# A change to a kernel

A Trainium2 kernel in raw Bass. Each change is traced through the code before it is run; then its result is given, and at the end why.

## The inputs

The reference program's inputs, by name, type and shape:

~~~text
dense_ctx: float32 [1024, 16]
ids: int32 [1024, 39]
tbl_0: float32 [125000, 16]
tbl_1: float32 [1000, 16]
tbl_2: float32 [1250, 16]
tbl_3: float32 [12500, 16]
tbl_4: float32 [1000, 16]
tbl_5: float32 [12500, 16]
tbl_6: float32 [125000, 16]
tbl_7: float32 [1000, 16]
tbl_8: float32 [125000, 16]
tbl_9: float32 [125000, 16]
tbl_10: float32 [12500, 16]
tbl_11: float32 [12500, 16]
tbl_12: float32 [1000, 16]
tbl_13: float32 [125000, 16]
tbl_14: float32 [1250, 16]
tbl_15: float32 [1250, 16]
tbl_16: float32 [12500, 16]
tbl_17: float32 [125000, 16]
tbl_18: float32 [125000, 16]
tbl_19: float32 [1250, 16]
tbl_20: float32 [1000, 16]
tbl_21: float32 [12500, 16]
tbl_22: float32 [125000, 16]
tbl_23: float32 [1250, 16]
tbl_24: float32 [12500, 16]
tbl_25: float32 [125000, 16]
tbl_26: float32 [12500, 16]
tbl_27: float32 [1000, 16]
tbl_28: float32 [1000, 16]
tbl_29: float32 [125000, 16]
tbl_30: float32 [1250, 16]
tbl_31: float32 [12500, 16]
tbl_32: float32 [125000, 16]
tbl_33: float32 [1250, 16]
tbl_34: float32 [1250, 16]
tbl_35: float32 [12500, 16]
tbl_36: float32 [1250, 16]
tbl_37: float32 [1250, 16]
tbl_38: float32 [125000, 16]
W_top1: float32 [272, 512]
b_top1: float32 [512]
W_top2: float32 [512, 256]
b_top2: float32 [256]
W_top3: float32 [256, 1]
L0_rec_W0: float32 [1521, 128]
L0_rec_W1: float32 [2496, 128]
L0_rec_W2: float32 [2496, 128]
L0_rec_b0: float32 [128]
L0_rec_b1: float32 [128]
L0_rec_b2: float32 [128]
~~~

## The kernel

This version passes the check below. Parts that the changes do not touch are left out, as marked.

~~~python
from contextlib import ExitStack
import concourse.bass as bass
from concourse import mybir
F32 = mybir.dt.float32
F32R = mybir.dt.float32r
I32 = mybir.dt.int32
U32 = mybir.dt.uint32
ALU = mybir.AluOpType
ACT = mybir.ActivationFunctionType
AX = mybir.AxisListType
P = 128
B, F, D, L = 1024, 39, 16, 128
H = L // 2
Q = H // 2
NB = B // P
DQ = 4
N = DQ * P
STEPS = B * D // N
PER_B = D // DQ
K = 3
R0 = K * F
T0 = 7
R0_LAST = 2 * F
XR = F + T0 * K - 1
XW = F + T0 * K - 2
NQ = 9
DN = 16
M1, M2 = 512, 256
KINDS = "GPGFFGPGFF" + "FGFGPFGFGF" + "FGFF"
UNITS = len(KINDS)
A_END, C_END = 10, 20
FIRST, LAST = -3, STEPS - 1
NZ, NH, NL = 8, 4, 4
IN_PSUM = range(1, STEPS - 1)
HALF = 2
LAST_AT, SPREAD_AT, COPY_AT = 4, 3, 7
LATE_A, LATE_C = (3, 8), (12, 19)
LATE = LATE_C + LATE_A
LATE_FROM = 25
POOL_FROM = 11
def present(r, u):
    if u < A_END:
        return -1 <= r <= STEPS - 2
    if u < C_END:
        return 0 <= r <= STEPS - 1
    return -3 <= r <= STEPS - 4
def kind(r, u):
    if ((r >= LATE_FROM and u in LATE_C) or (r > LATE_FROM and u in LATE_A)):
        return "G"
    k = KINDS[u]
    if k == "P":
        return "P" if r in IN_PSUM else "D"
    return "D" if k == "G" and (r < 0 or (r == 0 and u < POOL_FROM)) else k
def fresh(r):
    return (r + 3) % PER_B == 0
def lag(r):
    return 1 if r < 0 else 4
ORDER = [(r, u) for r in range(FIRST, LAST + 1) for u in range(UNITS) if present(r, u)]
NUM = {ru: g for g, ru in enumerate(ORDER)}
SPLIT = [ru for ru in ORDER if kind(*ru) != "F"]
SNUM = {ru: n for n, ru in enumerate(SPLIT)}
POOL_LO = {ru: n for n, ru in enumerate(ru for ru in SPLIT if kind(*ru) == "G")}
DVE_LO = {ru: n for n, ru in enumerate(ru for ru in SPLIT if kind(*ru) in "DP")}
HALVES = {ru: n for n, ru in enumerate(ru for ru in SPLIT if kind(*ru) == "P")}
IN_Z = [ru for ru in ORDER if kind(*ru) != "P"]
ZNUM = {ru: n for n, ru in enumerate(IN_Z)}
def z_slot(r, u):
    return ZNUM[r, u] % NZ
def z_before(r, u):
    n = ZNUM[r, u] - NZ
    return IN_Z[n] if n >= 0 else None
def behind(r, u, n):
    ru = ORDER[NUM[r, u] - n] if NUM[r, u] >= n else None
    return ru if ru in HALVES else None
def ring_before(r, u, ring):
    n = SNUM[r, u] - ring
    return SPLIT[n] if n >= 0 else None
def rows0(t):
    return R0 if t < T0 - 1 else R0_LAST
def runs(units):
    found = []
    for u in units:
        if found and (len(found[-1]) == 1 or u - found[-1][-1] == found[-1][-1] - found[-1][-2]):
            found[-1].append(u)
        else:
            found.append([u])
    return found
PAIRED = [u for u in range(UNITS) if u not in (A_END - 1, A_END) and u < C_END]
SPLIT_RUNS = [runs([u for u in PAIRED if (u < A_END) == (w == 0) and KINDS[u] != "F"]) for w in range(2)]
FULL_RUNS = [runs([u for u in PAIRED if (u < A_END) == (w == 0) and KINDS[u] == "F"]) for w in range(2)]
FIRST_FIELDS = 32
BESIDE = [(r, u) for r in (-2, -1) for u in range(UNITS) if present(r, u) for _ in range(2)]
GATHERED = (0, 11, 22, 32, F)
WARM = 7
def cin_tower(nc, dense, ids, tables, w_top1, b_top1, w_top2, b_top2, w_top3, w0, w1, w2, b0, b1, b2, out):
    xT = nc.dram_tensor("xT", [STEPS, XR, N], F32, kind="Internal").ap()
    w0_cols = nc.dram_tensor("w0_cols", [F, XW, L], F32, kind="Internal").ap()
    w0_rows = nc.dram_tensor("w0_rows", [XW, F, L], F32, kind="Internal").ap()
    with ExitStack() as ctx:
        def sb(name, shape, dt=F32):
            return ctx.enter_context(nc.sbuf_tensor(name, shape, dt))
        def sem(name):
            return ctx.enter_context(nc.semaphore(name))
        curY = ctx.enter_context(nc.psum_tensor("curY", [P, N], F32))
        curMM = ctx.enter_context(nc.psum_tensor("curM", [P, 2 * N], F32))
        curM = [curMM[:, 0:N], curMM[:, N:2 * N]]
        h1 = ctx.enter_context(nc.psum_tensor("h1", [P, 2 * N], F32))
        h2 = ctx.enter_context(nc.psum_tensor("h2", [P, 2 * N], F32))
        xk = ctx.enter_context(nc.psum_tensor("xk", [P, N], F32))
        ident = sb("ident", [P, P])
        idx = [sb(f"idx{i}", [P, F], I32) for i in range(2)]
        emb = [sb(f"emb{i}", [P, K * F * D]) for i in range(2)]
        xc = [sb(f"xc{i}", [F, N]) for i in range(2)]
        xs = sb("xs", [P, T0 * N])
        xr = [sb(f"xr{i}", [P, NQ * N]) for i in range(2)]
        xq = [sb(f"xq{i}", [P, 2 * N]) for i in range(2)]
        z = sb("z", [P, NZ, 2 * N])
        zh = sb("zh", [P, NH, 2 * N], F32R)
        zl = sb("zl", [P, NL, 2 * N], F32R)
        direct = [sb(f"direct{i}", [P, N]) for i in range(2)]
        last = sb("last", [P, N])
        zq = sb("zq", [P, 2, P, PER_B])
        zs = sb("zs", [P, 2, B])
        dT = sb("dT", [7 * DN, B])
        bias0 = sb("bias0", [P, 1])
        bias1 = sb("bias1", [P, 1])
        bias2 = sb("bias2", [P, 1])
        bt1 = sb("bt1", [P, M1 // P])
        bt2 = sb("bt2", [P, M2 // P])
        wt3 = sb("wt3", [P, M2 // P])
        nf = KINDS.count("F")
        wf = sb("wf", [P, nf, 2, L])
        wh = sb("wh", [P, UNITS - nf, 2, L], F32R)
        wl = sb("wl", [P, UNITS - nf, 2, L], F32R)
        wh_late = sb("wh_late", [P, len(LATE), 2, L], F32R)
        wl_late = sb("wl_late", [P, len(LATE), 2, L], F32R)
        def full_at(u):
            return KINDS[:u].count("F")
        def split_at(u):
            return u - full_at(u)
        stage0 = xs[:, 0:T0 * L].rearrange("p (t l) -> p t l", l=L)
        stage0r = xs[:, T0 * L:2 * T0 * L].rearrange("p (t l) -> p t l", l=L)
        stage1 = xr[0][:, 0:20 * L].rearrange("p (t l) -> p t l", l=L)
        stage2 = xr[1][:, 0:20 * L].rearrange("p (t l) -> p t l", l=L)
        wrapped = xr[1][0:F, 20 * L:20 * L + XR]
        picks = xr[1][0:R0, 21 * L:21 * L + T0 * R0].rearrange("p (t m) -> p t m", m=R0)
        x0 = xr[1][0:R0, 28 * L:28 * L + N]
        dn = z[:, 0, 0:NB * DN].rearrange("p (j c) -> p j c", c=DN)
        dn7 = z[:, 1, 0:NB * 7 * DN].rearrange("p (j g c) -> p j g c", g=7, c=DN)
        def staged(w, u):
            stage, at = (stage1, 2 * u) if w == 0 else (stage2, 2 * (u - A_END))
            return stage[:, at:at + 2, :]
        def staged_run(w, run):
            at = run[0] - w * A_END
            step = run[1] - run[0] if len(run) > 1 else 1
            pairs = (stage1, stage2)[w].rearrange("p (u a) l -> p u a l", a=2)
            return pairs[:, at:at + step * (len(run) - 1) + 1:step, :, :]
        def rows_of(u, a):
            if u >= C_END:
                return slice(0, rows0(2 * (u - C_END) + a))
            if (u, a) == (A_END - 1, 1):
                return slice(H, P)
            if (u, a) == (A_END, 1):
                return slice(0, H)
            return slice(0, P)
        def tiles_of(u):
            return 1 if u == UNITS - 1 else 2
        SPLIT0 = [u for u in range(C_END, UNITS) if KINDS[u] != "F"]
        HI_OPS = LO_OPS = len(SPLIT_RUNS[0]) + len(SPLIT_RUNS[1]) + len(SPLIT0)
        FULL_OPS = len(FULL_RUNS[0]) + len(FULL_RUNS[1]) + 4 + UNITS - C_END - len(SPLIT0)
        def split_rows(u):
            return R0 if u >= C_END else P
        CA, CB, CC = slice(0, N), slice(N, B - P), slice(B - P, B)
# ... lines 174 to 210 left out
        z_used = sem("z_used")
        z_second = sem("z_second")
        hi_second = sem("hi_second")
        lo_first = sem("lo_first")
# ... lines 215 to 238 left out
        def bank(r, layer):
            if r < 0:
                return curY if layer == 0 and r != -2 else curM[r == -2]
            return curM[(r + (layer - 1) % 3) % 2]
        def l0_bank(s):
            return bank(s - 3, 0)
        def xk_bank(s):
            return {1: h2[:, 0:N], 2: h2[:, N:2 * N]}.get(s, xk[:, :])
        def pick_banks(p):
            return (h1, curMM)[p % 2]
        TOP_BANKS = h1[:, 0:N], h1[:, N:2 * N], curY[:, :], xk[:, :], curM[1]
        def top_bank(i):
            return TOP_BANKS[i % 4 if i < 8 else 4 if i in (8, 13) else i - 9]
        def end_bank(i):
            return (h1[:, 0:N], h1[:, N:2 * N], curY[:, :], xk[:, :])[i]
        def top_cols(i):
            second = 4 <= i < 8 or 10 <= i < 12 or i == 13
            return (CB, B - P - N) if second else (CA, N)
        @block.gpsimd
        def _(pool):
            def load_ids(b, slot):
                pool.dma_start(idx[slot][:, :], ids[bass.ds(b * P, P), :]).then_inc(idx_loaded[slot], 16)
            def gather(f, slot, done):
                nc.gpsimd.indirect_dma_start(
                    out=emb[slot][:, f * D:(f + 1) * D], out_offset=None, in_=tables[f],
                    in_offset=bass.IndirectOffsetOnAxis(ap=idx[slot][:, f:f + 1].bitcast(U32), axis=0),
                ).then_inc(done, 16)
            def subtract(r, u):
                n = split_rows(u)
                before = ring_before(r, u, NL)
                if before is not None:
                    pool.wait_ge(z_used, NUM[before] + 1)
                pool.wait_ge(hi_ready, SNUM[r, u] + 1)
                nc.gpsimd.tensor_tensor(zl[0:n, SNUM[r, u] % NL, :], z[0:n, z_slot(r, u), :],
                                        zh[0:n, SNUM[r, u] % NH, :], ALU.subtract).then_inc(lo_pool, 1)
            def weight_lo_late(n):
                pool.wait_ge(w_hi, HI_OPS + n + 1)
                nc.gpsimd.tensor_tensor(wl_late[:, n, :, :], wf[:, full_at(LATE[n]), :, :], wh_late[:, n, :, :],
                                        ALU.subtract).then_inc(w_lo, 1)
            def round_(r):
                b = (r + 7) // 4
                part = (r + 7) % 4
                gathers = list(range(GATHERED[part], GATHERED[part + 1])) if 1 <= r <= 24 else []
                if r == 0:
                    b, gathers = 1, list(range(len(BESIDE), F))
                if gathers and r % 8 == 1:
                    pool.wait_ge(gathered_first, 16 * FIRST_FIELDS)
                    pool.wait_ge(gathered[0], 16 * (F - FIRST_FIELDS) + 16 * F * (r // 8))
                    load_ids(2 + 2 * (r // 8), 0)
                if gathers and r > 0 and part == 0:
                    pool.wait_ge(turned, 4 * (b - 1))
                    pool.nop(nofuse=True)
                spread = [u for u in range(UNITS) if present(r, u)]
                over = 15 if part == 3 else len(spread) - 2
                f = 0
                for n, u in enumerate(spread):
                    if kind(r, u) == "G":
                        subtract(r, u)
                    if r == LATE_FROM and 2 <= u < 2 + len(LATE):
                        weight_lo_late(u - 2)
                    if gathers and r > 0 and n == 2 and part == 0:
                        pool.wait_ge(idx_loaded[b % 2], 16 * (b // 2))
                        pool.nop(nofuse=True)
                    while f < len(gathers) and (n - 2) * len(gathers) >= f * over and n >= 2:
                        gather(gathers[f], b % 2, gathered[b % 2])
                        f += 1
                while f < len(gathers):
                    gather(gathers[f], b % 2, gathered[b % 2])
                    f += 1
                if r in (4, 12, 20):
                    pool.wait_ge(gathered[1], 16 * F + 16 * F * (r // 8))
                    load_ids(3 + 2 * (r // 8), 1)
            nc.gpsimd.memset(ident[:], 1.0).then_inc(ident_zeroed, 1)
            pool.wait_ge(ident_zeroed, 1)
            nc.gpsimd.affine_select(out=ident[:], in_=ident[:], compare_op=ALU.is_equal, fill=0.0, base=0,
                                    pattern=[[-1, P]], channel_multiplier=1).then_inc(ident_ready, 1)
            pool.wait_ge(first_idx_loaded[0], 16)
            for f in range(F):
                gather(f, 0, gathered_first if f < FIRST_FIELDS else gathered[0])
            pool.wait_ge(first_idx_loaded[1], 16)
            for f, ru in enumerate(BESIDE):
                pool.wait_ge(z_ready, NUM[ru] + 1)
                gather(f, 1, gathered[1])
            round_(0)
            for r in range(1, LAST + 1):
                round_(r)
        @block.sync
        def _(sp):
            def write_x(t, slot, x=None):
                x = xc[slot] if x is None else x
                to = xT[bass.ds(t, 1), :, :].rearrange("o f c -> (o f) c")
                sp.dma_start(to[0:F, :], x[0:F, :]).then_inc(xT_written[slot], 16)
                sp.dma_start(to[F:XR, :], x[0:XR - F, :]).then_inc(xT_written[slot], 16)
            def load_xs(t, p):
                for k in (0, 2, 1) if p < 3 else (0, 1):
                    nt = 2 if p < 3 else 1
                    src = bass.AP(xT.tensor, (t * XR + k + 2 * p * K) * N, [[N, F], [K * N, nt], [1, N]])
                    sp.dma_start(xs[k * F:(k + 1) * F, 2 * p * N:(2 * p + nt) * N].rearrange("p (t c) -> p t c", c=N),
                                 src).then_inc(xs_loaded[p], 16)
            def load_xr(t, slot, k):
                for a in (0, 2, 1, 3):
                    src = bass.AP(xT.tensor, (t * XR + 12 * k + a) * N, [[0, Q], [4 * N, 3], [1, N]])
                    sp.dma_start(xr[slot][a * Q:(a + 1) * Q, 3 * k * N:3 * (k + 1) * N].rearrange("p (q c) -> p q c", c=N),
                                 src).then_inc(xr_loaded[slot][k], 16)
            def load_xq(t, slot):
                for a in range(2):
                    src = bass.AP(xT.tensor, (t * XR + 4 * NQ + a) * N, [[0, H], [(2 - a) * N, 2], [1, N]])
                    sp.dma_start(xq[slot][a * H:(a + 1) * H, :].rearrange("p (q c) -> p q c", c=N),
                                 src).then_inc(xq_loaded[slot], 16)
            def round_(r):
                t = r + 3
                if t < STEPS:
                    sp.wait_ge(xc_copied, t + 1)
                    sp.nop(nofuse=True)
                    write_x(t, t % 2)
                    sp.wait_ge(xT_written[t % 2], 32 * (t // 2 + 1))
                    sp.nop(nofuse=True)
                    for p in range(4):
                        sp.wait_ge(z_ready, NUM[r - 1, C_END + p] + 1)
                        sp.nop(nofuse=True)
                        load_xs(t, p)
                t = r + 2
                if t < STEPS:
                    sp.wait_ge(z_ready, NUM[r, A_END] + 1)
                    sp.nop(nofuse=True)
                    load_xq(t, t % 2)
                    for k in range(3):
                        sp.wait_ge(z_ready, NUM[r, A_END + 3 * k + 3] + 1)
                        sp.nop(nofuse=True)
                        load_xr(t, t % 2, k)
            sp.dma_start(idx[0][:, :], ids[0:P, :]).then_inc(first_idx_loaded[0], 16)
            sp.dma_start(idx[1][:, :], ids[P:2 * P, :]).then_inc(first_idx_loaded[1], 16)
            w0v = w0.rearrange("(f g) l -> f g l", f=F)
            sp.dma_start(w0_cols[:, 0:F, :], w0v).then_inc(w0_copied, 16)
            sp.dma_start(w0_cols[:, F:XW, :], w0v[:, 0:XW - F, :]).then_inc(w0_copied, 16)
            sp.dma_start(w0_rows[0:F, :, :], w0v).then_inc(w0_copied, 16)
            sp.dma_start(w0_rows[F:XW, :, :], w0v[0:XW - F, :, :]).then_inc(w0_copied, 16)
            for w, stage, lay, half, done in ((w1, stage1, 0, H, w1_loaded), (w2, stage2, 2, 0, w2_loaded)):
                pairs = stage[:, lay:lay + 18, :].rearrange("p (q a) l -> p q a l", a=2)
                for a in range(2):
                    for i in (0, 2, 1, 3):
                        src = bass.AP(w.tensor, (i * H + Q * ((i + a) % 2)) * L, [[L, Q], [4 * H * L, NQ], [1, L]])
                        sp.dma_start(pairs[i * Q:(i + 1) * Q, :, a, :], src).then_inc(done, 16)
                at = (18 + lay) % 20
                sp.dma_start(stage[:, at, :], w[4 * NQ * H:4 * NQ * H + P, :]).then_inc(done, 16)
                sp.dma_start(stage[half:half + H, at + 1, :], w[4 * NQ * H + P:F * H, :]).then_inc(done, 16)
            sp.wait_ge(w0_copied, 64)
            sp.wait_ge(w0_zeroed, 1)
            for k in range(K):
                nt = T0 if k < 2 else T0 - 1
                src = bass.AP(w0_cols.tensor, k * L, [[(XW + 1) * L, F], [K * L, nt], [1, L]])
                sp.dma_start(stage0[k * F:(k + 1) * F, 0:nt, :], src).then_inc(w0_loaded, 16)
                t = 1 if k == 0 else 0
                src = bass.AP(w0_rows.tensor, (K * t + k) * F * L, [[(F + 1) * L, F], [K * F * L, nt - t], [1, L]])
                sp.dma_start(stage0r[k * F:(k + 1) * F, t:nt, :], src).then_inc(w0_loaded, 16)
            sp.dma_start(dn, dense.rearrange("(j p) c -> p j c", p=P)).then_inc(dense_loaded, 16)
            with nc.allow_non_contiguous_dma(reason="a few small columns"):
                sp.dma_start(bias0[:, :], b0.rearrange("(l o) -> l o", o=1)).then_inc(small_loaded, 16)
                sp.dma_start(bias1[:, :], b1.rearrange("(l o) -> l o", o=1)).then_inc(small_loaded, 16)
                sp.dma_start(bias2[:, :], b2.rearrange("(l o) -> l o", o=1)).then_inc(small_loaded, 16)
                sp.dma_start(bt1[:, :], b_top1.rearrange("(m p) -> p m", p=P)).then_inc(small_loaded, 16)
                sp.dma_start(bt2[:, :], b_top2.rearrange("(m p) -> p m", p=P)).then_inc(small_loaded, 16)
                sp.dma_start(wt3[:, :], w_top3.rearrange("(m p) o -> p (m o)", p=P)).then_inc(small_loaded, 16)
            sp.wait_ge(xc_copied, 1)
            write_x(0, 0, x0)
            sp.wait_ge(xc_copied, 2)
            write_x(1, 1)
            sp.wait_ge(w_hi, HI_OPS)
            sp.wait_ge(w_lo, LO_OPS)
            sp.wait_ge(w_full, FULL_OPS)
            sp.wait_ge(xT_written[1], 32)
            for p in range(4):
                load_xs(1, p)
            sp.wait_ge(xT_written[0], 32)
            load_xr(0, 0, 0)
            sp.wait_ge(xc_copied, 3)
            write_x(2, 0)
            for k in range(1, 3):
                load_xr(0, 0, k)
            load_xq(0, 0)
            sp.wait_ge(xT_written[0], 64)
            for p in range(4):
                sp.wait_ge(z_ready, NUM[-2, C_END + p] + 1)
                load_xs(2, p)
            sp.wait_ge(picked, 4)
            for k in range(3):
                load_xr(1, 1, k)
            load_xq(1, 1)
            round_(0)
            for r in range(1, LAST + 1):
                if r == STEPS - 3:
                    sp.wait_ge(z_ready, NUM[STEPS - 4, UNITS - 1] + 1)
                    sp.dma_start(wAB, w_top1[0:2 * P, :].rearrange("(k p) m -> p k m", p=P)).then_inc(top_loaded, 16)
                    sp.dma_start(wt2, w_top2.rearrange("(k p) m -> p k m", p=P)).then_inc(top_loaded, 16)
                    for m in range(M1 // P):
                        sp.dma_start(wC[m * Q:m * Q + DN, :], w_top1[2 * P:2 * P + DN, m * P:(m + 1) * P]).then_inc(top_loaded, 16)
                round_(r)
            outv = out.rearrange("b o -> o b")
            sp.wait_ge(top_read, 13)
            sp.dma_start(outv[:, CA], y).then_inc(out_written, 16)
            sp.wait_ge(out_written, 16)
            sp.wait_ge(top_read, 14)
            sp.wait_ge(end_read, 7)
            sp.dma_start(outv[:, N:B], direct[0][0:1, :]).then_inc(out_written, 16)
            sp.wait_ge(out_written, 32)
        @block.vector
        def _(dve):
            def weight_full(w, run):
                n = len(run)
                nc.vector.tensor_copy(wf[:, full_at(run[0]):full_at(run[0]) + n, :, :],
                                      staged_run(w, run)).then_inc(w_full, 1)
            def weight_lo(w, run):
                n, at = len(run), split_at(run[0])
                nc.vector.tensor_tensor(wl[:, at:at + n, :, :], staged_run(w, run), wh[:, at:at + n, :, :],
                                        ALU.subtract).then_inc(w_lo, 1)
            nc.vector.memset(stage0r[0:F, 0, :], 0.0).then_inc(w0_zeroed, 1)
            nc.vector.memset(ones[:, :], 1.0).then_inc(ones_ready, 1)
            done = 0
            for w, loaded in enumerate((w1_loaded, w2_loaded)):
                dve.wait_ge(loaded, 16 * 10)
                for run in FULL_RUNS[w]:
                    weight_full(w, run)
                u = A_END - 1 + w
                for a in range(2):
                    rows = rows_of(u, a)
                    nc.vector.tensor_copy(wf[rows, full_at(u), a, :], staged(w, u)[rows, a, :]).then_inc(w_full, 1)
                for run in SPLIT_RUNS[w]:
                    done += 1
                    dve.wait_ge(w_hi, done)
                    weight_lo(w, run)
            dve.wait_ge(w0_loaded, 16 * 2 * K)
            dve.wait_ge(w0_zeroed, 1)
            for u in sorted(range(C_END, UNITS), key=lambda u: KINDS[u] == "F"):
                n, t, nt = rows0(2 * (u - C_END)), 2 * (u - C_END), tiles_of(u)
                to = wf[0:n, full_at(u), 0:nt, :] if KINDS[u] == "F" else stage0[0:n, t:t + nt, :]
                nc.vector.tensor_tensor(to, stage0[0:n, t:t + nt, :], stage0r[0:n, t:t + nt, :],
                                        ALU.add).then_inc(w_full if KINDS[u] == "F" else w0_summed, 1)
            for u in range(C_END, UNITS):
                if KINDS[u] != "F":
                    done += 1
                    dve.wait_ge(w_hi, done)
# ... lines 480 to 491 left out
            def z_free(r, u):
                before = z_before(r, u)
                if before is not None and kind(*before) == "G":
                    dve.wait_ge(lo_pool, POOL_LO[before] + 1)
                if before is not None and kind(*before) == "D":
                    dve.wait_ge(lo_dve, DVE_LO[before] + 1)
                if before is not None and kind(*before) == "F":
                    dve.wait_ge(z_used, NUM[before] + 1)
            def pair(x, h, slot):
                return nc.vector.tensor_tensor(z[:, slot, :].rearrange("p (a n) -> p a n", a=2), x, h, ALU.mult)
# ... lines 502 to 515 left out
            def product2(r, u):
                s = r
                if u == A_END:
                    dve.wait_ge(read1, 7 * (s + 1))
                z_free(r, u)
                if u == A_END:
                    pair(xq[s % 2][:, :].rearrange("p (a n) -> p a n", a=2),
                         h2[:, 0:N].unsqueeze(1).to_broadcast([P, 2, N]), z_slot(r, u)).then_inc(z_ready, 1)
                else:
                    q = u - A_END - 1
                    x = xr[s % 2][:, q * N:(q + 1) * N].unsqueeze(1).to_broadcast([P, 2, N])
                    pair(x, h2[:, :].rearrange("p (a n) -> p a n", a=2), z_slot(r, u)).then_inc(z_ready, 1)
            def product0(r, u):
                s = r + 3
                if u == C_END:
                    dve.wait_ge(turned, s + 1)
                p = u - C_END
                each = 48 if p < 3 else 32
                t = 2 * (u - C_END)
                n, nt = rows0(t), tiles_of(u)
                if s == 0:
                    dve.wait_ge(xc_copied, 1)
                    dve.wait_ge(picked, p + 1)
                    z_free(r, u)
                    x = x0[0:n, :].unsqueeze(1).to_broadcast([n, nt, N])
                    nc.vector.tensor_tensor(z[0:n, z_slot(r, u), 0:nt * N].rearrange("p (a c) -> p a c", a=nt), x,
                                            pick_banks(p)[0:n, 0:nt * N].rearrange("p (a c) -> p a c", a=nt),
                                            ALU.mult).then_inc(z_ready, 1)
                    return
                dve.wait_ge(xs_loaded[p], each * s)
                z_free(r, u)
                x = xk_bank(s)[0:n, :].rearrange("p (d b) -> p b d", d=DQ).unsqueeze(1).to_broadcast([n, nt, P, DQ])
                nc.vector.tensor_tensor(
                    z[0:n, z_slot(r, u), 0:nt * N].rearrange("p (a b d) -> p a b d", a=nt, d=DQ), x,
                    xs[0:n, t * N:(t + nt) * N].rearrange("p (a b d) -> p a b d", a=nt, d=DQ),
                    ALU.mult).then_inc(z_ready, 1)
            def product_half(r, u, a):
                done = z_ready if a == 0 else z_second
                if a == 0 and HALVES[r, u] > 0:
                    dve.wait_ge(lo_dve, DVE_LO[r, u])
                if a == 1:
                    dve.wait_ge(lo_first, HALVES[r, u] + 1)
                s, q, h = (r + 1, u, h1) if u < A_END else (r, u - A_END - 1, h2)
                if u < A_END and u % 3 == 0:
                    dve.wait_ge(xr_loaded[s % 2][u // 3], 64 * (s // 2 + 1))
                nc.vector.tensor_tensor(curY[:, :], xr[s % 2][:, q * N:(q + 1) * N], h[:, a * N:(a + 1) * N],
                                        ALU.mult).then_inc(done, 1)
            def subtract_half(r, u, a):
                before = ring_before(r, u, NL)
                if before is not None:
                    dve.wait_ge(z_used, NUM[before] + 1)
                if a == 0:
                    dve.wait_ge(hi_ready, SNUM[r, u] + 1)
                else:
                    dve.wait_ge(hi_second, HALVES[r, u] + 1)
                cols = slice(a * N, (a + 1) * N)
                nc.vector.tensor_tensor(zl[:, SNUM[r, u] % NL, cols], curY[:, :], zh[:, SNUM[r, u] % NH, cols],
                                        ALU.subtract).then_inc(lo_dve if a == 1 else lo_first, 1)
            def subtract(r, u):
                n = split_rows(u)
                before = ring_before(r, u, NL)
                if before is not None:
                    dve.wait_ge(z_used, NUM[before] + 1)
                dve.wait_ge(hi_ready, SNUM[r, u] + 1)
                nc.vector.tensor_tensor(zl[0:n, SNUM[r, u] % NL, :], z[0:n, z_slot(r, u), :],
                                        zh[0:n, SNUM[r, u] % NH, :], ALU.subtract).then_inc(lo_dve, 1)
            def sum_d(src, w, s, done, whole, b):
                nc.vector.tensor_reduce(zq[:, w, :, s % PER_B], src[:, :].rearrange("p (b d) -> p b d", d=DQ),
                                        AX.X, ALU.add).then_inc(done, 1)
                if s % PER_B == PER_B - 1:
                    dve.wait_ge(done, s + 1)
                    nc.vector.tensor_reduce(zs[:, w, bass.ds(b * P, P)], zq[:, w, :, :], AX.X, ALU.add).then_inc(whole, 1)
            def sum_direct(s):
                dve.wait_ge(read0, 7 * (s + 1))
                dve.wait_ge(read1, 7 * (s + 1))
                if s >= PER_B and s % PER_B == 0:
                    dve.wait_ge(allA, s // PER_B)
                sum_d(direct[s % 2], 0, s, sumA, allA, s // PER_B)
            def sum_last(s):
                dve.wait_ge(read2, s + 1)
                if s >= PER_B and s % PER_B == 0:
                    dve.wait_ge(allB, s // PER_B)
                sum_d(last, 1, s, sumB, allB, s // PER_B)
            def weigh_top(g):
                (first, second), n = (hid2B, B - P - N) if g else (hid2A, N)
                dve.wait_ge(top_read, 12 if g else 10)
                nc.vector.tensor_scalar(first[:, 0:n], first[:, 0:n], wt3[:, 0:1], None, ALU.mult).then_inc(top_weighted, 1)
                dve.wait_ge(top_weighted, g + 1)
                nc.vector.scalar_tensor_tensor(first[:, 0:n], second[:, 0:n], wt3[:, 1:2], first[:, 0:n],
                                               ALU.mult, ALU.add).then_inc(top_sum, 1)
            def round_(r):
                for u in range(UNITS):
                    if not present(r, u):
                        continue
                    second, finished = behind(r, u, HALF), behind(r, u, 2 * HALF)
                    if finished:
                        subtract_half(*finished, 1)
                    if second:
                        subtract_half(*second, 0)
                        product_half(*second, 1)
                    if kind(r, u) == "P":
                        product_half(r, u, 0)
                    elif u < A_END:
                        product1(r, u)
                    elif u < C_END:
                        product2(r, u)
                    else:
                        product0(r, u)
                    if u == 3 and r >= 0:
                        sum_direct(r)
                    if u == 13 and r >= 1:
                        sum_last(r - 1)
                    if u == A_END + NZ - 1 and r == LAST:
                        weigh_top(0)
                        weigh_top(1)
                    for back in (1, 4):
                        lo = ORDER[NUM[r, u] - back] if NUM[r, u] >= back else None
                        if lo is not None and lag(lo[0]) == back and kind(*lo) == "D":
                            subtract(*lo)
            for r in range(FIRST, 1):
                round_(r)
            for r in range(1, LAST):
                round_(r)
            sum_direct(LAST)
            round_(LAST)
            sum_last(LAST)
        @block.scalar
        def _(act):
            for w, loaded in enumerate((w1_loaded, w2_loaded)):
                act.wait_ge(loaded, 16 * 10)
                for run in SPLIT_RUNS[w]:
                    n, at = len(run), split_at(run[0])
                    nc.scalar.activation(wh[:, at:at + n, :, :], staged_run(w, run), ACT.Copy).then_inc(w_hi, 1)
            for n, u in enumerate(SPLIT0):
                act.wait_ge(w0_summed, n + 1)
                nc.scalar.activation(wh[0:R0, split_at(u), :, :], stage0[0:R0, 2 * (u - C_END):2 * (u - C_END) + 2, :],
                                     ACT.Copy).then_inc(w_hi, 1)
            act.wait_ge(dense_loaded, 16)
            nc.scalar.activation(dn7, dn.unsqueeze(2).to_broadcast([P, NB, 7, DN]), ACT.Copy).then_inc(dense_spread, 1)
            act.wait_ge(dense_turned, 1)
            nc.scalar.activation(dT[:, 0:N], curY[0:7 * DN, :], ACT.Copy).then_inc(dense_copied, 1)
            nc.scalar.activation(dT[:, N:B], curM[1][0:7 * DN, :], ACT.Copy).then_inc(dense_copied, 1)
            def hi_half(r, u, a):
                if a == 0:
                    act.wait_ge(z_ready, NUM[r, u] + 1)
                else:
                    act.wait_ge(z_second, HALVES[r, u] + 1)
                before = ring_before(r, u, NH)
                if before is not None:
                    act.wait_ge(z_used, NUM[before] + 1)
                nc.scalar.activation(zh[:, SNUM[r, u] % NH, a * N:(a + 1) * N], curY[:, :],
                                     ACT.Copy).then_inc(hi_ready if a == 0 else hi_second, 1)
            def hi(r, u):
                second = behind(r, u, HALF)
                if second:
                    hi_half(*second, 1)
                if kind(r, u) == "P":
                    hi_half(r, u, 0)
                elif kind(r, u) != "F":
                    n = split_rows(u)
                    act.wait_ge(z_ready, NUM[r, u] + 1)
                    before = ring_before(r, u, NH)
                    if before is not None:
                        act.wait_ge(z_used, NUM[before] + 1)
                    nc.scalar.activation(zh[0:n, SNUM[r, u] % NH, :], z[0:n, z_slot(r, u), :],
                                         ACT.Copy).then_inc(hi_ready, 1)
            def copy_first_emb():
                act.wait_ge(gathered_first, 16 * FIRST_FIELDS)
                cut = FIRST_FIELDS * D
                to = emb[0][:, F * D:].rearrange("p (k c) -> p k c", k=K - 1)
                nc.scalar.activation(to[:, :, 0:cut], emb[0][:, 0:cut].unsqueeze(1).to_broadcast([P, K - 1, cut]), ACT.Copy)
                act.wait_ge(gathered[0], 16 * (F - FIRST_FIELDS))
                nc.scalar.activation(to[:, :, cut:], emb[0][:, cut:F * D].unsqueeze(1).to_broadcast([P, K - 1, F * D - cut]),
                                     ACT.Copy).then_inc(emb_copied, 1)
            def copy_emb(b):
                act.wait_ge(gathered[b % 2], 16 * F * (b // 2 + 1) - 16 * FIRST_FIELDS * (b % 2 == 0))
                nc.scalar.activation(emb[b % 2][:, F * D:].rearrange("p (k c) -> p k c", k=K - 1),
                                     emb[b % 2][:, 0:F * D].unsqueeze(1).to_broadcast([P, K - 1, F * D]),
                                     ACT.Copy).then_inc(emb_copied, 1)
            def copy_x0():
                act.wait_ge(w_lo, LO_OPS)
                act.wait_ge(w_full, FULL_OPS)
                act.wait_ge(turned, 1)
                nc.scalar.activation(x0.rearrange("p (b d) -> p b d", d=DQ),
                                     xk[0:R0, :].rearrange("p (d b) -> p b d", d=DQ), ACT.Copy).then_inc(xc_copied, 1)
            def copy_xc(t):
                act.wait_ge(turned, t + 1)
                if t >= 3:
                    act.wait_ge(xT_written[t % 2], 32 * (t // 2))
                nc.scalar.activation(xc[t % 2][:, :].rearrange("p (b d) -> p b d", d=DQ),
                                     xk_bank(t)[0:F, :].rearrange("p (d b) -> p b d", d=DQ), ACT.Copy).then_inc(xc_copied, 1)
            def relu(dst, src, bias, done):
                nc.scalar.activation(dst, src, ACT.Relu, bias=bias).then_inc(done, 1)
            def take(i, h, cur, bias, done, to):
                if i < 2:
                    relu(h[i * H:(i + 1) * H, 0:N], cur[0:H, :], bias[0:H, :], done)
                elif i < 6:
                    p, f = (i - 2) * Q, (i - 1) % 2 * Q
                    relu(h[p:p + Q, N:2 * N], cur[f:f + Q, :], bias[f:f + Q, :], done)
                else:
                    relu(to, cur[H:P, :], bias[H:P, :], done)
            def take0(r, i):
                s = r + 2
                if i == 0:
                    act.wait_ge(z_used, NUM[r - 1, UNITS - 1] + 1)
                    if r >= -1:
                        act.wait_ge(z_ready, NUM[r, A_END - 1] + 1)
                    if s >= 2:
                        act.wait_ge(sumA, s - 1)
                take(i, h1, l0_bank(s), bias0, read0, direct[s % 2][0:H, :])
            def take1(r, i):
                s = r + 1
                if i == 0:
                    act.wait_ge(z_used, NUM[r, A_END - 1] + 1)
                    act.wait_ge(z_ready, NUM[r, C_END - 1 if r >= 0 else UNITS - 1] + 1)
                    if s >= 2:
                        act.wait_ge(sumA, s - 1)
                take(i, h2, bank(r, 1), bias1, read1, direct[s % 2][H:P, :])
            def weight_hi_late(n):
                nc.scalar.activation(wh_late[:, n, :, :], wf[:, full_at(LATE[n]), :, :], ACT.Copy).then_inc(w_hi, 1)
            def take2(s):
                act.wait_ge(z_used, NUM[s, C_END - 1] + 1)
                if s >= 1:
                    act.wait_ge(sumB, s)
                relu(last[:, :], bank(s, 2), bias2[:, :], read2)
# ... lines 741 to 772 left out
            for r in range(FIRST, 1):
                round_(r)
            for r in range(1, LAST):
                round_(r)
            take2(LAST - 1)
            def read_top(i):
                act.wait_ge(top_done, i + 1)
                cur, cols, n = top_bank(i), *top_cols(i)
                if i < 8:
                    hid = hidB if i >= 4 else hidA
                    relu(hid[:, i % 4, 0:n], cur[:, 0:n], bt1[:, i % 4:i % 4 + 1], top_read)
                elif i < 12:
                    hid = hid2B if i >= 10 else hid2A
                    relu(hid[i % 2][:, 0:n], cur[:, 0:n], bt2[:, i % 2:i % 2 + 1], top_read)
                else:
                    to = y if i == 12 else direct[0][0:1, 0:n]
                    nc.scalar.activation(to, cur[0:1, 0:n], ACT.Copy).then_inc(top_read, 1)
            units = [u for u in range(UNITS) if present(LAST, u) and kind(LAST, u) != "F"]
            early = [u for u in units if u - A_END < NZ][:NH]
            for i in range(13):
                read_top(i)
                for u in {3: early[0:2], 8: early[2:3], 10: early[3:4]}.get(i, ()):
                    hi(LAST, u)
            for u in units[len(early):]:
                hi(LAST, u)
            take2(LAST)
            act.wait_ge(sumA, STEPS - 1)
            read_top(13)
# ... lines 801 to 809 left out
        def _(pe):
            def turn(t, b):
                ev = emb[b % 2][:, :].rearrange("p (f d) -> p d f", d=D)
                for c in range(DQ):
                    mm = nc.tensor.transpose(xk_bank(t)[0:R0, c * P:(c + 1) * P], ev[:, DQ * (t % PER_B) + c, :],
                                             ident[:, :])
                mm.then_inc(turned, 1)
            def contract(r, u, cur, start, stop):
                n = tiles_of(u)
                if kind(r, u) == "F":
                    pe.wait_ge(z_ready, NUM[r, u] + 1)
                    order = (1, 0) if u == A_END else range(n)
# ... lines 822 to 826 left out
                else:
                    h, l, w = SNUM[r, u] % NH, SNUM[r, u] % NL, split_at(u)
                    w_low, w_high = wl, wh
                    if KINDS[u] == "F":
                        w, w_low, w_high = LATE.index(u), wl_late, wh_late
                        if r <= LATE_FROM + 1:
# ... lines 833 to 835 left out
                    for a in range(n):
                        if kind(r, u) == "P" and a == 1:
                            pe.wait_ge(hi_second, HALVES[r, u] + 1)
                        rows = rows_of(u, a)
                        cols = slice(a * N, (a + 1) * N)
                        nc.tensor.matmul(cur[:, :], w_low[rows, w, a, :], zh[rows, h, cols], start=start and a == 0, stop=False)
                        nc.tensor.matmul(cur[:, :], w_high[rows, w, a, :], zh[rows, h, cols], start=False, stop=False)
                    if kind(r, u) == "G":
                        pe.wait_ge(lo_pool, POOL_LO[r, u] + 1)
                    else:
# ... lines 846 to 889 left out
            for c in range(WARM):
                nc.tensor.matmul(h1[:, c % 2 * N:(c % 2 + 1) * N], ident[:, :], emb[0][:, 0:N], start=True, stop=True)
            def pick(p):
                for a in range(2 if p < 3 else 1):
                    n = rows0(2 * p + a)
                    mm = nc.tensor.matmul(pick_banks(p)[0:n, a * N:(a + 1) * N], picks[:, 2 * p + a, 0:n], x0,
                                          start=True, stop=True)
                mm.then_inc(picked, 1)
            pe.wait_ge(emb_copied, 1)
# ... lines 899 to 912 left out
            for r in range(FIRST, 1):
                round_(r)
            for r in range(1, LAST):
                round_(r)
            pe.wait_ge(top_loaded, 16 * 6)
            pe.wait_ge(read0, 7 * STEPS)
            pe.wait_ge(z_ready, NUM[LAST - 1, A_END - 1] + 1)
            pe.wait_ge(xc_copied, STEPS)
            pe.wait_ge(allA, NB - 1)
            pe.wait_ge(allB, NB - 1)
            pe.wait_ge(read1, 7 * STEPS)
            def dense_part(i, first):
                cols, n = top_cols(i)
                m = slice(i % 4 * Q, i % 4 * Q + DN)
                return nc.tensor.matmul(top_bank(i)[:, 0:n], wC[m, :], dT[m, cols], start=first, stop=not first)
            def sums_part(i, first):
                cols, n = top_cols(i)
                mc = slice(i % 4 * P, (i % 4 + 1) * P)
                for k in range(2):
                    mm = nc.tensor.matmul(top_bank(i)[:, 0:n], wAB[:, k, mc], zs[:, k, cols], start=first and k == 0,
                                          stop=not first and k == 1)
                return mm
            def layer2(i):
                _, n = top_cols(i)
                hid = hidB if i >= 10 else hidA
                for k in range(4):
                    mm = nc.tensor.matmul(top_bank(i)[:, 0:n], wt2[:, k, i % 2 * P:(i % 2 + 1) * P], hid[:, k, 0:n],
                                          start=k == 0, stop=k == 3)
                mm.then_inc(top_done, 1)
            def layer3(i):
                _, n = top_cols(i)
                pe.wait_ge(ones_ready, 1)
                pe.wait_ge(top_sum, i - 11)
                nc.tensor.matmul(top_bank(i)[0:1, 0:n], ones[:, :], (hid2A, hid2B)[i - 12][0][:, 0:n],
                                 start=True, stop=True).then_inc(top_done, 1)
            for i in range(4):
                dense_part(i, True)
            for i in range(4):
                sums_part(i, False).then_inc(top_done, 1)
            for i in range(4, 8):
                pe.wait_ge(top_read, i - 3)
                sums_part(i, True)
            for i in range(4, 8):
                dense_part(i, False).then_inc(top_done, 1)
# ... lines 957 to 964 left out
            layer3(12)
            round_(LAST)
            pe.wait_ge(top_read, 13)
            pe.wait_ge(allA, NB)
            for m in range(4):
                rows = slice(m * Q, m * Q + DN)
                nc.tensor.matmul(end_bank(m)[:, 0:P], wC[rows, :], dT[rows, CC], start=True, stop=False)
            for m in range(4):
                mc = slice(m * P, (m + 1) * P)
# ... lines 974 to 976 left out
            for m in range(4):
                mc = slice(m * P, (m + 1) * P)
                nc.tensor.matmul(end_bank(m)[:, 0:P], wAB[:, 1, mc], zs[:, 1, CC], start=False, stop=True).then_inc(end_done, 1)
            for m in range(2):
                for k in range(4):
# ... lines 982 to 989 left out
_TBL = [f"tbl_{f}" for f in range(F)]
_INS = (["dense_ctx", "ids"] + _TBL + ["W_top1", "b_top1", "W_top2", "b_top2", "W_top3"]
        + ["L0_rec_W0", "L0_rec_W1", "L0_rec_W2", "L0_rec_b0", "L0_rec_b1", "L0_rec_b2"])
def kernel(**inputs):
# ... lines 994 to 999 left out
    for name in _INS:
        a = _np.ascontiguousarray(inputs[name])
        arrays[f"in_{name}_dram"] = a
        aps[name] = nc.dram_tensor(f"in_{name}_dram", a.shape, _mybir.dt.from_np(a.dtype), kind="ExternalInput").ap()
    out = nc.dram_tensor("out_0_dram", (B, 1), F32, kind="ExternalOutput").ap()
# ... lines 1005 to 1009 left out
~~~

## The check

Each version is built for the chip and then run in the instruction-level simulator with its race detector on. The run must end, and the outputs must be finite and agree with the reference within bounds. A version can fail by a data race, a semaphore race, a deadlock, NaN or inf, wrong values, a read of memory that it has not written, or a refusal by the build. The simulator fills memory that was never written with NaN and refuses most reads of bytes that still belong to an earlier tile.

## Change 1, to the kernel above

~~~diff
--- before.py
+++ after.py
@@ -26,15 +26,15 @@
 NQ = 9
 DN = 16
 M1, M2 = 512, 256
-KINDS = "GPGFFGPGFF" + "FGFGPFGFGF" + "FGFF"
+KINDS = "GPGFFGPGFF" + "FGPGFFGPGF" + "FGFF"
 UNITS = len(KINDS)
 A_END, C_END = 10, 20
 FIRST, LAST = -3, STEPS - 1
-NZ, NH, NL = 8, 4, 4
+NZ, NH, NL = 7, 4, 4
 IN_PSUM = range(1, STEPS - 1)
 HALF = 2
 LAST_AT, SPREAD_AT, COPY_AT = 4, 3, 7
-LATE_A, LATE_C = (3, 8), (12, 19)
+LATE_A, LATE_C = (3, 8), (14, 19)
 LATE = LATE_C + LATE_A
 LATE_FROM = 25
 POOL_FROM = 11
~~~

### Trace

1. Hunks.
- `KINDS`: the middle block goes from "FGFGPFGFGF" to "FGPGFFGPGF". Units 10..19 become F G P G F F G P G F. This touches `kind`, `SPLIT`, `HALVES`, `IN_Z`, the runs, `curY`, `wf/wh/wl`.
- `NZ` 8 to 7: touches the shape of `z`, `z_slot`, `z_before`, the `weigh_top` trigger `u == A_END + NZ - 1`, and `early`.
- `LATE_C` (12, 19) to (14, 19): touches `kind` from round 25, `wh_late`, `wl_late`.

2. Weights. The F count in the middle block goes from 5 to 4, so `wf` loses a unit and `wh`, `wl` gain one each. Growth is 1 KiB per partition, against 4 KiB freed from `z`. `SPLIT_RUNS[1]` over 11,12,13,16,17,18 is [11,12,13],[16,17,18]; `FULL_RUNS[1]` is [14,19 excluded by step]: over 14,15,19 it is [14,15],[19]. Within each run `split_at` and `full_at` are consecutive. `HI_OPS`, `FULL_OPS` are computed from the runs. Units 9 and 10 stay F, and `LATE` = (14,19,3,8) are all F, so `full_at(LATE[n])` is valid.

3. P spacing on `curY`. P units are now 1, 6, 12, 17. A P unit holds `curY` from u to u+4, where `subtract_half(*finished, 1)` comes before the next product. The gaps are 5, 6, 5 and 8, so no halves overlap. `product_half` waits `lo_dve >= DVE_LO[r, u]`, which counts all earlier P and D units; (r,12) finishes at u=16, before (r,17) starts. (r,17) finishes at u=21, present for r ≤ 28. In rounds 29 and 30 units 20..23 are absent. (29,17) finishes at (30,1): `finished` is handled first, then `product_half(30,1,0)`, which waits on that `lo_dve` increment. Distance is exactly 4, and the order holds.

4. Round 30 into round 31. `STEPS` = 32, `LAST` = 31, `IN_PSUM` = 1..30, so (30,17) is a P unit. Round 31 holds only u=10..19. ORDER runs (30,17),(30,18),(30,19),(31,10),(31,11). `behind(30,19,2)` = (30,17): first subtract, second product and `hi_half(...,1)` all fall in round 30. `behind(31,11,4)` = (30,17): `subtract_half(30,17,1)` runs in DVE's `round_(LAST)`. In the passing code the last P was (30,14), finished at (30,18).

5. Does anything wait on that late subtract before DVE reaches it? DVE order in round 31 is `product2(31,10)`, then at u=11 the subtract.
- `product2(31,10)` waits `dve.wait_ge(read1, 7 * (s + 1))` with s=31, i.e. 224.
- `read1` reaches 7·(s+1) through `take1(r)` with s = r+1, so 224 needs `take1(30)`.
- `take1(30,0)` waits `z_used >= NUM[30,9]+1` and `z_ready >= NUM[30,19]+1`. Neither needs the contract of (30,17).
- `z_free(31,10)`: `IN_Z` backwards is (30,19),(30,18),(30,16),(30,15),(30,14),(30,13),(30,11). Seven back is (30,11), kind G, so it waits `lo_pool`. That Pool subtract needs earlier `z_used` and `hi_ready` of (30,11).
- DVE first runs `sum_direct(LAST)`: `read0` and `read1` at 224.

6. The Scalar order decides whether `take1(30)` is issued ahead of a wait on PE. After `round_(30)` comes `take2(LAST - 1)`, which waits `z_used >= NUM[30,19]+1`. That needs PE's contract of (30,17), hence `lo_dve` from DVE at (31,11), hence `read1` = 224. The body of Scalar's `round_` is left out, as is the end of `contract`. The PE line `pe.wait_ge(read1, 7 * STEPS)` precedes all `top_done` increments, and after `take2(30)` Scalar prints no `take1`; so all of `take1(30)` is issued inside `round_(30)`. No cycle passes through `take2(30)`.

7. `hi(30,18)` and `hi(30,19)` (G from round 25) wait on `z_used` of the unit 4 back in `SPLIT`: (30,13) and (30,14). Both precede (30,17) on PE. `subtract_half(30,17,1)` waits for (30,12) used and `hi_second`. All of these can be met, so PE finishes round 30 once DVE passes (31,11).

8. `curY` against the top layers. `TOP_BANKS[2]` is `curY`, but PE's `dense_part` follows its `round_(30)`. That round includes the low matmuls of (30,17), which need `zl` from the final subtract. The last DVE read of `curY` therefore precedes PE's write, by way of the `lo_dve` branch whose lines are left out.

9. Round 31 with `NZ` = 7. Kinds: 10 F, 11 G, 12 D, 13 G, 14 G, 15 F, 16 G, 17 D, 18 G, 19 G. `early` = [11,12,13,14]. PE reaches `round_(LAST)` only after `layer3(12)`, which waits `top_sum`. `weigh_top` is issued after u=16. Products 10..16 use seven slots whose predecessors lie in round 30: (31,16) follows (30,19). `subtract(31,12)` is issued at u=16, after `weigh_top`, since lag is 4. `hi(31,11..14)` wait on (30,16..19) used, which is met. `product2(31,17)` needs (31,10) used, and comes after `weigh_top`, so no cycle forms.

10. Steady slots. D units of round 0 are subtracted 4 later, inside the 7-slot distance. `dn`, `dn7` use slots 0 and 1, which still exist. Every reuse of a product's `z` slot goes through `z_free`. A G unit's ACT read is covered by Pool's `hi_ready` wait.

11. Weighing. No certain fault appears in the printed lines. The riskiest new access is DVE's read of `curY` for (30,17) in round 31, against PE's `dense_part` write. It is closed by `then_inc(lo_dve ...)` ahead of PE's end of round 30. A deadlock through the unprinted Scalar ordering is the next risk. The forecast is a pass.

Verdict before the run: it passes the check (chance of passing: 66 in 100).

### Result

The version failed with a data race.

~~~text
RaceCondition: Single-core race (core 0)
WRITE(xr1) without proper synchronization with prior op READ(xr1) which is DVE instruction #131, but this WRITE is only synchronized with DVE instructions through #128. The current op is SDMA packets on HWDGE queue of SP (qSPDynamicHW) engines 0,1,2,3,4,5,6,7,8,9,10,11,12,13,14,15 (#137 on engine 0).
Prior Instruction I-3777 : DVE TensorTensor wait:S[lo_first]>=3 out=[dt.float32@curY_set:[[512, 128], [1, 512]]] in=[dt.float32@xr1_set+512:[[4608, 128], [1, 512]], dt.float32@h2_set+512:[[1024, 128], [1, 512]]] op=AluOpType.mult  update:S[z_second]++1
Current Instruction I-2170 :  SP DMACopy out=[dt.float32@xr1_set:[[4608, 32], [512, 3], [1, 512]]] in=[dt.float32@xT_set+90624:[[0, 32], [2048, 3], [1, 512]]] queue=qSPDynamicHW mode=Copy oob_is_err=True cce_op=AluOpType.bypass single_packet=False ant_dge_precooked=True  update:S[xr_loaded1_0]+=16
~~~

## Trying a fix

The current line is SP's load into `xr[1]`: 90624 / 512 = 177 = 3 * 59, so `load_xr(3, 1, 0)` in round 1, overwriting q = 0 to 2. It waits for `z_ready` of (1,13). The prior line reads `xr1` at 512 (q = 1) and `h2` at 512: the second half of (1,12), with `lo_first` >= 3. DVE's #128 is the product of (1,13), #129 is `sum_last(0)`, #130 is `subtract_half`, and #131 is this `product_half`, issued at u = 14. The new `KINDS` made unit 12 a P unit. The SP wait must cover #131; `z_ready` of (1,14), #132, follows it in DVE order. P unit 17 (q = 6, k = 2) finishes reading before product 19, and that load already waits for 19; k = 1 has no P unit.

~~~diff
--- before.py
+++ after.py
@@ -364,5 +364,5 @@
                     load_xq(t, t % 2)
                     for k in range(3):
-                        sp.wait_ge(z_ready, NUM[r, A_END + 3 * k + 3] + 1)
+                        sp.wait_ge(z_ready, NUM[r, A_END + (4, 6, 9)[k]] + 1)
                         sp.nop(nofuse=True)
                         load_xr(t, t % 2, k)
~~~

Only the k = 0 wait moves, from unit 13 to unit 14, past the second half of unit 12. Units 16 and 19 remain the waits for k = 1 and 2. Unit 14 is present in every round that loads, and its product needs nothing from this load, so no cycle is added. `h2` reuse waits for unit 19 and is covered. The remaining risk is a hidden fault in the end rounds or in left-out lines, with seven `z` slots and (30,17) finishing in round 31. Chance of passing: 80 in 100.

The patched version deadlocked.

~~~text
DeadlockException: Deadlock detected!
simulate(): machine quiescent with 35 timeline(s) still parked — deadlock:
  core 0 I-14256: parked on DeviceAcquire { device: Engine { engine: PE, component: WAIT_STAGE }, role: OTHER, parts: DeviceParts { mask: 65535, mode: 0 } }
  core 0 I-14256: parked on SemWait { wait: SyncWait { sync_type: semaphore, id: 144, ant_name: Some("lo_dve"), wait_mode: sem_ge_imm, wait_value: Some(139), wait_reg: None }, receive_overhead_ns: 29 }
  core 0 I-14257: parked on DeviceAcquire { device: Engine { engine: PE, component: WAIT_STAGE }, role: OTHER, parts: DeviceParts { mask: 65535, mode: 0 } }
  core 0 I-14259: parked on DeviceAcquire { device: Engine { engine: PE, component: WAIT_STAGE }, role: OTHER, parts: DeviceParts { mask: 65535, mode: 0 } }
[cut]
~~~

### A second try, on top of the first

The first fault is gone: the run passed the `xr1` load, and a fault it hid now shows. PE is parked on `lo_dve` >= 139. The D and P units count 1 + 1 + 7 + 8 in rounds -3 to 0, 4 * 30 in rounds 1 to 30, making 137, then (31,12) as 138 and (31,17) as 139. From round 0 on, DVE issues a D unit's `subtract` four units later. For (31,12) that is u = 16. For (31,17) it would be u = 21, which is not present in round 31, so that subtract is never issued. The old `KINDS` had its last D unit at 14, subtracted at 18. The new P at 17 set this off. DVE must issue the leftover subtract after `round_(LAST)` and before `sum_last(LAST)`, whose `read2` wait depends on PE. The remaining lines of the message are cut.

~~~diff
--- before.py
+++ after.py
@@ -639,4 +639,7 @@
             sum_direct(LAST)
             round_(LAST)
+            for u in range(C_END - lag(LAST), C_END):
+                if kind(LAST, u) == "D":
+                    subtract(LAST, u)
             sum_last(LAST)
         @block.scalar
~~~

Among units 16 to 19 of round 31 only 17 is of kind D, so the loop adds one subtract and `lo_dve` reaches 139. It waits for (31,12) used, whose own subtract is issued at unit 16, and for Scalar's high part of (31,17); neither depends on it. PE can then finish the round and `read2` can rise. The remaining risk is a race or wrong values in the top layers after this point, partly in left-out lines. Chance of passing: 84 in 100.

The patched version passed the check.

The pass confirms both patches together. The second run already got past the load that failed; the loop after `round_(LAST)` has run only together with the moved wait. PE's wait on `lo_dve` stands in left-out lines of `contract`; the value 139 in the message and the count of `DVE_LO` tie it to (31,17). The patched version was not run on a chip. Both faults are cured. The k = 0 load waits for unit 14's product even in round 0, where unit 12 has no halves and the wait for unit 13 would be enough. `(4, 6, 9)` is written for this `KINDS`; another P placement needs a recount.

## Why change 1 failed

The rule comes from the code: a reload must wait for the last read of its columns, the delayed half included, and each delayed subtract needs a later place in DVE's program that issues it, in a unit or after the last round. Before the change, P unit 14 read its second half ahead of unit 16's product, which k = 1 waited for.

A chip is exposed too: the Trainium skill, "Trainium Architecture — The Big Picture", calls unsynchronised access to the same memory a real hazard. DVE could multiply by step 3's row instead of step 1's.

The trace in hindsight. No step followed SP's `round_` or the reuse of `xr`. Step 1's list of what `KINDS` touches left `xr` out, and step 3 followed only the output of `product_half`, not its input `xr[s % 2][:, q * N:(q + 1) * N]`. The printed code showed the gap: `behind(r, u, HALF)` delays the second read, and `load_xr` was not held for it.

Step 9 lists (31,17) as D and finds the place of `subtract(31,12)`, but does not ask where `subtract(31,17)` is issued. With `ORDER` ending at (31,19) there was no such place, as the second run confirmed. Step 11's "No certain fault appears in the printed lines" was false. Step 3's spacing on `curY` holds on recount.

To carry over. When a change moves a unit whose work is issued in delayed parts, find the last delayed read of each input buffer and check that the wait before the write that reuses it, by a DMA or by another engine, covers that read. Check also that each delayed part is still issued at the end, from a later unit of the last round or from code after it.
